# A change to a kernel

A Trainium2 kernel in raw Bass. Each change is traced through the code before it is run; then its result is given, and at the end why.

## The inputs

From the reference program:

~~~python
kernel_name = 'mk_prb_d1_jaxref_r4_b26716'
_drawn_inputs = setup_inputs
def setup_inputs(seed: int=0):
    np.random.seed(seed)
    _w = jnp.asarray
    def _L0_attn_setup():
        import jax, jax.numpy as jnp
        import numpy as np
        import math
        D_MODEL = 512
        NUM_HEADS = 16
        HEAD_DIM = D_MODEL // NUM_HEADS
        key = jax.random.key(seed)
        k_x, k_wqkv, k_bqkv, k_wo, k_bo = jax.random.split(key, 5)
        B, S = (2, 512)
        scale = 1.0 / math.sqrt(D_MODEL)
        return {'x': jax.random.normal(k_x, (B, S, D_MODEL), dtype=jnp.float32), 'w_qkv': jax.random.normal(k_wqkv, (3 * D_MODEL, D_MODEL), dtype=jnp.float32) * scale, 'b_qkv': jax.random.normal(k_bqkv, (3 * D_MODEL,), dtype=jnp.float32) * 0.01, 'w_out': jax.random.normal(k_wo, (D_MODEL, D_MODEL), dtype=jnp.float32) * scale, 'b_out': jax.random.normal(k_bo, (D_MODEL,), dtype=jnp.float32) * 0.01}
    _L0_attn_in = _L0_attn_setup()
    def _L0_ffn_setup():
        import jax, jax.numpy as jnp
        import numpy as np
        HIDDEN = 512
        INTER = 1408
        B, S = (2, 512)
        def _ternary(key, shape):
            return jax.random.randint(key, shape, -1, 2).astype(jnp.float32)
        key = jax.random.key(seed)
        ks = jax.random.split(key, 7)
        x = jax.random.normal(ks[0], (B, S, HIDDEN), dtype=jnp.float32)
        gate_w = _ternary(ks[1], (INTER, HIDDEN))
        up_w = _ternary(ks[2], (INTER, HIDDEN))
        down_w = _ternary(ks[3], (HIDDEN, INTER))
        gate_s = jax.random.uniform(ks[4], (INTER,), minval=0.01, maxval=0.1, dtype=jnp.float32)
        up_s = jax.random.uniform(ks[5], (INTER,), minval=0.01, maxval=0.1, dtype=jnp.float32)
        down_s = jax.random.uniform(ks[6], (HIDDEN,), minval=0.01, maxval=0.1, dtype=jnp.float32)
        return {'x': x, 'gate_w': gate_w, 'up_w': up_w, 'down_w': down_w, 'gate_s': gate_s, 'up_s': up_s, 'down_s': down_s}
    _L0_ffn_in = _L0_ffn_setup()
    _d = {'L0_attn_x': _L0_attn_in['x'], 'L0_attn_w_qkv': _L0_attn_in['w_qkv'], 'L0_attn_b_qkv': _L0_attn_in['b_qkv'], 'L0_attn_w_out': _L0_attn_in['w_out'], 'L0_attn_b_out': _L0_attn_in['b_out'], 'L0_ffn_gate_w': _L0_ffn_in['gate_w'], 'L0_ffn_up_w': _L0_ffn_in['up_w'], 'L0_ffn_down_w': _L0_ffn_in['down_w'], 'L0_ffn_gate_s': _L0_ffn_in['gate_s'], 'L0_ffn_up_s': _L0_ffn_in['up_s'], 'L0_ffn_down_s': _L0_ffn_in['down_s']}
    _x0 = _d['L0_attn_x']
    _d['L0_attn_x'] = jax.random.normal(jax.random.fold_in(jax.random.key(seed), 1), (16, 512, 512), dtype=_x0.dtype)
    del _x0
    return _d
def setup_inputs(seed=0):
    import zlib
    import numpy as np
    out = dict(_drawn_inputs(seed))
    spreads = {}
    factors = {'L0_attn_b_qkv': 8.0, 'L0_attn_b_out': 8.0}
    for name, (base, spread) in spreads.items():
        noise = np.random.default_rng([zlib.crc32(name.encode()), seed]).standard_normal(out[name].shape)
        drawn = base * np.exp(spread * noise) if base else spread * noise
        out[name] = jnp.asarray(drawn.astype(out[name].dtype))
    for name, factor in factors.items():
        out[name] = (out[name] * factor).astype(out[name].dtype)
    return out
~~~

## The kernel

This version passes the check below. Parts that the changes do not touch are left out, as marked.

~~~python
from contextlib import ExitStack
import math
import concourse.bass as bass
from concourse import mybir
F32 = mybir.dt.float32
F16 = mybir.dt.float16
I32 = mybir.dt.int32
ALU = mybir.AluOpType
ACT = mybir.ActivationFunctionType
AX = mybir.AxisListType.X
ABSMAX = bass.bass_isa.ReduceOp.absmax
P = 128
B, S, D = 16, 512, 512
H, HD = 16, 32
FF = 1408
EPS = 1e-5
DC = D // P
TT = S // P
NT = FF // P
QK = 2 * D // P
E3 = 3 * D
HG = P // HD
KQ = 3 * HD
MROWS = 2
KS_ROWS = KQ + MROWS
MSCALE = 1024.0
BIGHALF = 32768.0
OW = 66
HSHIFT = 2.0 ** -7
# ... lines 30 to 36 stand in the diff
    qk_hi=QK, v_hi=TT, max_stored=H, exp_done=H, p_hi=H, o_lo_part=H, tanh_done=NT, h_hi=NT,
    attn_t_done=DC, x_t_done=DC,
    qk_lo=QK, v_biased=TT, v_lo=TT, block_max=4 * H, max_hi=H, max_lo=H, gated=NT, hidden=NT, h_lo=NT,
    o_recip=H, o_sum=H, o_norm=H, o_hi=H, o_lo=H,
# ... lines 41 to 60 stand in the diff
            return ctx.enter_context(nc.sbuf_tensor(name, shape, dt))
        weights = sb("weights", [P, 2 * (DC * (E3 + D + 2 * FF) + NT * D)], F16)
# ... lines 63 to 69 stand in the diff
        ident = sb("ident", [P, P], F16)
        big_ident = sb("big_ident", [P, P], F16)
        future = sb("future", [P, P], F16)
        bqk = sb("bqk", [P, QK])
        gs = sb("gs", [P, NT])
        us = sb("us", [P, NT])
        tanh_scale = sb("tanh_scale", [P, NT])
        h_scale = sb("h_scale", [P, NT])
# ... lines 78 to 81 left out
        cst = sb("cst", [P, 8])
# ... lines 83 to 89 left out
        minus_max = sb("minus_max", [P, TT])
        max_hl = sb("max_hl", [P, TT, 2], F16)
        o_lo_sb = sb("o_lo_sb", [P, TT, HD])
        o_tmp = sb("o_tmp", [P, TT, HD])
        l_recip = sb("l_recip", [P, TT])
        ps = ctx.enter_context(nc.psum_tensor("ps", [P, 8, 512], F32))
        ps_flat = ps[:, :, :].rearrange("p b n -> p (b n)")
# ... lines 97 to 99 left out
        o_ht = o_p + n_p
        o_oh = o_ht + n_h
        def area(offset, n):
            return arena[:, offset:offset + n]
        ks = area(o_ks, n_stack).rearrange("p (s n) -> p s n", s=H)
        qs = area(o_qs, n_stack).rearrange("p (s n) -> p s n", s=H)
        vv = area(o_vv, n_v).rearrange("p (k h w) -> p k h w", k=TT, h=H)
        p32 = [area(o_p + 2 * PW * i, 2 * PW).bitcast(F32) for i in range(2)]
        p32_blocks = [area(o_p + 2 * PW * i, 2 * 3 * 512).bitcast(F32)
                      .rearrange("p (a n) -> p a n", a=3)[:, :, 0:P] for i in range(2)]
# ... lines 110 to 116 stand in the diff
        res = area(o_vv, 2 * TT * D).bitcast(F32).rearrange("p (t n) -> p t n", t=TT)
        x_in = area(o_p, 2 * TT * D).bitcast(F32).rearrange("p (t n) -> p t n", t=TT)
        x_hl = area(o_p + 2 * TT * D, 2 * TT * D).rearrange("p (w t n) -> p w t n", w=2, t=TT)
        sizes = [DC * E3, DC * D, DC * FF, DC * FF, NT * D]
# ... lines 121 to 124 left out
        wqkv, wout, wgate, wup, wdown = [[wview(i, w, c) for w in range(2)]
                                         for i, c in enumerate([DC, DC, DC, DC, NT])]
# ... lines 127 to 130 left out
        sem = {n: ctx.enter_context(nc.semaphore(n)) for n in PER}
        weights_loaded = [ctx.enter_context(nc.semaphore(f"weights_loaded{i}")) for i in range(5)]
        smalls_loaded = ctx.enter_context(nc.semaphore("smalls_loaded"))
        matrix_max = ctx.enter_context(nc.semaphore("matrix_max"))
        max_reduced = ctx.enter_context(nc.semaphore("max_reduced"))
        scales_done = ctx.enter_context(nc.semaphore("scales_done"))
        w_hi_done = ctx.enter_context(nc.semaphore("w_hi_done"))
        w_lo_done = ctx.enter_context(nc.semaphore("w_lo_done"))
# ... lines 139 to 145 stand in the diff
        N_SCALES_ALL = 14
        N_CONSTS = 8
        @block.sync
        def _(sp):
# ... lines 150 to 156 left out
            ]):
                sp.dma_start(dst, src, allow_slow_non_contiguous=True).then_inc(smalls_loaded, 16)
            for i in PREP:
                if i == 4:
                    sp.wait_ge(w_lo_done, 1)
                sp.dma_start(staged[i].rearrange("p (c n) -> p c n", c=chunks[i]),
                             sources[i].rearrange("(c p) n -> p c n", p=P)).then_inc(weights_loaded[i], 16)
# ... lines 164 to 176 stand in the diff
                for t in range(TT):
                    sp.dma_start(res[:, t, :], x[b].rearrange("(t p) n -> p t n", p=P)[:, t, :])\
                      .then_inc(sem["res_loaded"], 16)
                for t in range(TT):
                    sp.wait_ge(sem["out_added"], at(b, "out_added", t + 1))
                    sp.dma_start(out[b].rearrange("(t p) n -> p t n", p=P)[:, t, :], res[:, t, :])\
                      .then_inc(sem["out_stored"], 16)
# ... lines 184 to 187 left out
            sp.wait_ge(sem["out_stored"], B * PER["out_stored"])
        @block.tensor
        def _(pe):
            def mm(o, l, r, start, stop):
                return nc.tensor.matmul(o, lhsT=l, rhs=r, start=start, stop=stop, skip_group_check=True)
# ... lines 193 to 209 left out
            gu_has_lo = pe.value_load(lo_flag[0:1, 0:1].bitcast(I32))
            down_has_lo = pe.value_load(lo_flag[0:1, 1:2].bitcast(I32))
            def three(o, wts, rhs_of, wsl, n):
                for k, (a, v) in enumerate([(0, 0), (1, 0), (0, 1)]):
# ... lines 214 to 250 stand in the diff
                    for n, (qts) in enumerate([(3,), (0, 2), (1,)]):
                        if n == 2 and s > 0:
                            pe.wait_ge(sem["exp_done"], at(b, "exp_done", s))
                        for qt in qts:
                            bank, col = AOFF[qt]
                            w = (qt + 1) * P
                            mm(ps[:, bank, col:col + w], qs[0:KQ, s, qt * P:(qt + 1) * P],
                               ks[0:KQ, s, 0:w], True, False)
                            last = mm(ps[:, bank, col + w - P:col + w], big_ident[:, :], future[:, :], False, True)
                        last.then_inc(sem["max_scores_ready"], 1)
                def max_rows(s):
                    pe.wait_ge(sem["max_lo"], at(b, "max_lo", s + 1))
                    for qt in range(TT):
                        last = mm(ps[0:MROWS, 3, qt * P:(qt + 1) * P], max_hl[:, qt, :], ident[:, :], True, True)
                    last.then_inc(sem["max_rows_ready"], 1)
                def scores(s):
                    pe.wait_ge(sem["max_stored"], at(b, "max_stored", s + 1))
                    for kt in (0, 1, 3, 2):
                        w = S - kt * P
                        last = mm(ps_flat[:, POFF[kt]:POFF[kt] + w], ks[0:KS_ROWS, s, kt * P:(kt + 1) * P],
# ... lines 271 to 277 stand in the diff
                    else:
                        pe.wait_ge(sem["o_sum"], at(b, "o_sum", s))
                    pe.wait_ge(sem["p_lo"], at(b, "p_lo", s + 1))
                    for qt in range(TT):
                        for kt in range(qt + 1):
                            cols = slice(POFF[kt] + (qt - kt) * P, POFF[kt] + (qt - kt + 1) * P)
                            mm(ps[:, 5, qt * OW:(qt + 1) * OW], ph[s % 2][:, cols], vv[:, kt, h, :], kt == 0, False)
# ... lines 285 to 328 stand in the diff
                    pe.wait_ge(sem["hidden"], at(b, "hidden", NT))
                    for c in range(DC):
                        for w in range(2):
                            for t in range(TT):
                                last = nc.tensor.transpose(
# ... lines 334 to 336 left out
                def project(t):
                    pe.wait_ge(sem["ffn_scaled"], at(b, "ffn_scaled", t + 1))
                    if t == 0:
                        pe.wait_ge(sem["attn_t_done"], at(b, "attn_t_done", DC))
                    toks = slice(t * P, (t + 1) * P)
                    for k, (a, v) in enumerate([(0, 0), (1, 0), (0, 1)]):
                        for c in range(DC):
# ... lines 344 to 353 stand in the diff
                if not last_row:
                    turn_x(b + 1)
                project(2)
# ... lines 357 to 362 left out
        def _(act):
            act.wait_ge(scales_done, N_SCALES)
            for n, i in enumerate(PREP):
                if i == 4:
                    act.wait_ge(scales_done, 2 * N_SCALES)
                nc.scalar.activation(weights[:, offs[i]:offs[i] + sizes[i]], staged[i], ACT.Copy,
                                     scale=inv[:, i:i + 1]).then_inc(w_hi_done, 1)
            act.wait_ge(scales_done, N_SCALES_ALL)
            def keep_x(b, first):
                if not first:
                    act.wait_ge(sem["up_ready"], at(b - 1, "up_ready", NT))
                for c in range(DC):
                    act.wait_ge(sem["x_turned"], at(b, "x_turned", c + 1))
                    nc.scalar.copy(x_t[:, c, :, :].rearrange("p w n -> p (w n)"),
# ... lines 377 to 432 stand in the diff
                        act.wait_ge(sem["scores_ready"], at(b, "scores_ready", H))
                    nc.scalar.copy(o_t[:, c, :, :].rearrange("p w n -> p (w n)"),
                                   ps[:, 4 + c, :].bitcast(F16)).then_inc(sem["attn_t_done"], 1)
                if not last_row:
# ... lines 437 to 442 left out
        def _(dve):
# ... lines 444 to 507 left out
                dve.wait_ge(sem["x_loaded"], at(b, "x_loaded", 16))
# ... lines 509 to 515 left out
            def normalise(b, t):
                dve.wait_ge(sem["ln_rstd"], at(b, "ln_rstd", 1))
                v.tensor_scalar(x_in[:, t, :], x_in[:, t, :], moments[:, t, 0:1], rstd[:, t:t + 1],
                                ALU.subtract, ALU.mult).then_inc(sem["ln_norm"], 1)
                dve.wait_ge(sem["ln_norm"], at(b, "ln_norm", t + 1))
                v.tensor_copy(x_hl[:, 0, t, :], x_in[:, t, :]).then_inc(sem["ln_hi"], 1)
                dve.wait_ge(sem["ln_hi"], at(b, "ln_hi", t + 1))
                v.tensor_tensor(x_hl[:, 1, t, :], x_in[:, t, :], x_hl[:, 0, t, :], ALU.subtract)\
                    .then_inc(sem["ln_lo"], 1)
            layernorm(0, True)
# ... lines 526 to 593 stand in the diff
                                           in1=ffn_out[:, t, :], op0=ALU.mult, op1=ALU.add)\
                        .then_inc(sem["both_added"], 1)
                    dve.wait_ge(sem["both_added"], at(b, "both_added", t + 1))
                    dve.wait_ge(sem["x_plus_bias"], at(b, "x_plus_bias", t + 1))
# ... lines 598 to 614 stand in the diff
                    combine(t)
            row(0, False)
            with dve.Fori(1, B - 1) as b:
                row(b, False)
            row(B - 1, True)
        @block.gpsimd
        def _(pool):
# ... lines 622 to 649 left out
                    pool.wait_ge(sem["out_stored"], at(b - 1, "out_stored", 16 * TT))
                edge = vv[:, :, :, HD:HD + 2].rearrange("p k h w -> p (k h) w")
                pool.wait_ge(sem["x_t_done"], at(b, "x_t_done", DC)).then_inc(wait_over["pool"], 1)
# ... lines 653 to 658 left out
                    g.tensor_tensor(pl[s % 2], p32[s % 2], ph[s % 2], ALU.subtract).then_inc(sem["p_lo"], 1)
# ... lines 660 to 663 left out
                        pool.wait_ge(sem["exp_done"], at(b, "exp_done", s + 1)).then_inc(wait_over["pool"], 1)
# ... lines 665 to 673 left out
                    pool.wait_ge(sem["res_loaded"], at(b, "res_loaded", 16 * TT))
# ... lines 675 to 679 left out
            row(B - 1, True)
def kernel(L0_attn_x, L0_attn_w_qkv, L0_attn_b_qkv, L0_attn_w_out, L0_attn_b_out, L0_ffn_gate_w, L0_ffn_up_w,
           L0_ffn_down_w, L0_ffn_gate_s, L0_ffn_up_s, L0_ffn_down_s):
# ... lines 683 to 689 stand in the diff
        "gate_t": np.asarray(L0_ffn_gate_w).T, "up_t": np.asarray(L0_ffn_up_w).T,
        "down_t": np.asarray(L0_ffn_down_w).T,
# ... lines 692 to 699 left out
~~~

## The check

Each version is built for the chip and then run in the instruction-level simulator with its race detector on. The run must end, and the outputs must be finite and agree with the reference within bounds. A version can fail by a data race, a semaphore race, a deadlock, NaN or inf, wrong values, a read of memory that it has not written, or a refusal by the build. The simulator fills memory that was never written with NaN and refuses most reads of bytes that still belong to an earlier tile.

## Change 1, to the kernel above

~~~diff
--- before.py
+++ after.py
@@ -30,7 +30,30 @@
 PW = 1280
 POFF = [0, 512, 1024, 896]
 AOFF = [(4, 0), (2, 256), (4, 128), (3, 0)]
-N_STACK_DMA = 12
+PARTS = dict(v=3, q=3, k=3, g=2, u=2)
+QK_BEFORE = {1: 1, 3: 2, 5: 3}
+ITEMS = [("v", 2), ("v", 3)]
+for f in range(NT):
+    if f in QK_BEFORE:
+        ITEMS += [("q", QK_BEFORE[f]), ("k", QK_BEFORE[f])]
+    ITEMS += [("g", f), ("u", f)]
+STEPS = range(-1, H + 1)
+PLACES = {-1: (3, 3, 2)} | {s: (2, 1, 1) for s in range(H - 1)}
+def lay_out():
+    parts = [(n, k) for n, (kind, _) in enumerate(ITEMS) for k in range(PARTS[kind])]
+    placed, ends = {}, {}
+    for step, counts in PLACES.items():
+        for place, count in enumerate(counts):
+            placed[step, place], parts = parts[:count], parts[count:]
+            for n, k in placed[step, place]:
+                if k == PARTS[ITEMS[n][0]] - 1:
+                    ends.setdefault((step, place), []).append(n)
+    assert not parts
+    return placed, ends
+PLACED, ENDS = lay_out()
+def qk_count(kind, t):
+    return 2 * t + (kind == "k") + 1
+STACK_DMAS = 6
 PER = dict(
     qk_ready=QK, v_ready=TT, max_scores_ready=3 * H, max_rows_ready=H, scores_ready=H, pv_ready=H,
     gate_ready=NT, up_ready=NT, down_ready=TT, proj_ready=TT, attn_turned=DC, x_turned=DC,
@@ -41,20 +64,14 @@
     ffn_scaled=TT, both_added=TT, out_added=TT,
     ln_stats=TT, ln_moments=TT, ln_vareps=1, ln_norm=TT, ln_hi=TT, ln_lo=TT, ln_rstd=1,
     masked=H, p_lo=H, ones_set=1, x_plus_bias=TT,
-    q_stacked=16 * N_STACK_DMA, k_stacked=16 * N_STACK_DMA, x_loaded=16, res_loaded=16 * TT,
+    stacked0=16 * STACK_DMAS * DC, stacked1=16 * STACK_DMAS * DC, stacked2=16 * STACK_DMAS * DC,
+    stacked3=16 * STACK_DMAS * DC, x_loaded=16, res_loaded=16 * TT,
     out_stored=16 * TT,
 )
 LN_SEMS = {"ln_stats", "ln_moments", "ln_vareps", "ln_norm", "ln_hi", "ln_lo", "ln_rstd", "x_loaded",
            "x_turned", "x_t_done"}
 def at(b, name, n):
     return b * PER[name] + n
-def gate_step(f):
-    return -1 + (f * H) // NT
-STEPS = range(-1, H + 1)
-GATE_AT = {gate_step(f): f for f in range(NT)}
-UP_AT = {gate_step(f) + 1: f for f in range(NT)}
-def head_of(slot):
-    return (slot % DC) * HG + slot // DC
 def block_program(nc, x, w_qkv_t, b_qkv, w_out_t, b_out, gate_t, up_t, down_t, gate_s, up_s, down_s, out):
     with ExitStack() as ctx:
         def sb(name, shape, dt=F32):
@@ -63,7 +80,8 @@
         x_t = sb("x_t", [P, DC, 2, S], F16)
         n_stack, n_v, n_p, n_h, n_o = H * S, TT * H * OW, 8 * PW, 2 * NT * S, 2 * TT * D
         arena = sb("arena", [P, 2 * n_stack + n_v + n_p + n_h + n_o], F16)
-        hidden_tmp = sb("hidden_tmp", [P, S])
+        stage = sb("stage", [P, 2, 2, 2, S], F16)
+        hidden_tmp = sb("hidden_tmp", [P, 2, S])
         bout_bc = sb("bout_bc", [P, D])
         downs_bc = sb("downs_bc", [P, D])
         bv_bc = sb("bv_bc", [P, D])
@@ -110,7 +128,6 @@
         ph = [area(o_p + 4 * PW + PW * i, PW) for i in range(2)]
         pl = [area(o_p + 6 * PW + PW * i, PW) for i in range(2)]
         h_t = area(o_ht, n_h).rearrange("p (w i n) -> p w i n", w=2, i=NT)
-        stage = area(o_ht, 4 * DC * S).rearrange("p (s w t n) -> p s w t n", s=2, w=2, t=DC)
         o_hl = area(o_oh, n_o).rearrange("p (w t n) -> p w t n", w=2, t=TT)
         o_t = area(o_qs, 2 * DC * S).rearrange("p (c w n) -> p c w n", c=DC, w=2)
         ffn_out = area(o_qs + 2 * DC * S, 2 * TT * D).bitcast(F32).rearrange("p (t n) -> p t n", t=TT)
@@ -139,7 +156,7 @@
         lo_found = ctx.enter_context(nc.semaphore("lo_found"))
         flags_done = ctx.enter_context(nc.semaphore("flags_done"))
         consts_done = ctx.enter_context(nc.semaphore("consts_done"))
-        wait_over = {e: ctx.enter_context(nc.semaphore(f"wait_over_{e}")) for e in ("dve", "pool")}
+        wait_over = {e: ctx.enter_context(nc.semaphore(f"wait_over_{e}")) for e in ("dve", "pool", "sp")}
         block = ctx.enter_context(nc.Block())
         PREP = [0, 2, 3, 1, 4]
         N_SCALES = 3
@@ -164,13 +181,20 @@
             sp.wait_ge(w_lo_done, 5)
             sp.dma_start(x_in, x[0].rearrange("(t p) n -> p t n", p=P)).then_inc(sem["x_loaded"], 16)
             def row(b, last):
-                for side, (dst, name) in enumerate([(qs, "q_stacked"), (ks, "k_stacked")]):
-                    sp.wait_ge(sem["qk_lo"], at(b, "qk_lo", DC * (side + 1)))
+                for t in range(DC):
                     for j in range(HG):
-                        for g in range(3):
-                            part = [(0, 0, 1), (0, 1, 0)][side][g]
-                            sp.dma_start(dst[g * HD:(g + 1) * HD, j * DC:(j + 1) * DC, :],
-                                         stage[j * HD:(j + 1) * HD, side, part, :, :]).then_inc(sem[name], 16)
+                        name = f"stacked{j}"
+                        if t:
+                            sp.wait_ge(sem[name], at(b, name, 16 * STACK_DMAS * t)).then_inc(wait_over["sp"], 1)
+                        for side, dst in enumerate([qs, ks]):
+                            if j == 0:
+                                sp.wait_ge(sem["qk_lo"], at(b, "qk_lo", 2 * t + side + 1))\
+                                  .then_inc(wait_over["sp"], 1)
+                            for g in range(3):
+                                part = [(0, 0, 1), (0, 1, 0)][side][g]
+                                sp.dma_start(dst[g * HD:(g + 1) * HD, t * HG + j, :],
+                                             stage[j * HD:(j + 1) * HD, t % 2, side, part, :])\
+                                  .then_inc(sem[name], 16)
                 sp.wait_ge(sem["pv_ready"], at(b, "pv_ready", H))
                 if not last:
                     sp.dma_start(x_in, x[b + 1].rearrange("(t p) n -> p t n", p=P)).then_inc(sem["x_loaded"], 16)
@@ -214,37 +238,74 @@
                     for c in range(n):
                         last = mm(o, wts[a][:, c, wsl], rhs_of(v, c), k == 0 and c == 0, k == 2 and c == n - 1)
                 return last
-            def ffn_in(o, wts, i):
-                cols = slice(i * P, (i + 1) * P)
-                for c in range(DC):
-                    mm(o, wts[0][:, c, cols], x_t[:, c, 0, :], c == 0, False)
-                with pe.If(gu_has_lo != 0):
+            def row(b, first, last_row):
+                def qk_part(bank, kind, t, k):
+                    a, v = [(0, 0), (1, 0), (0, 1)][k]
+                    col = (t + (DC if kind == "k" else 0)) * P
                     for c in range(DC):
-                        mm(o, wts[1][:, c, cols], x_t[:, c, 0, :], False, False)
-                for c in range(DC):
-                    last = mm(o, wts[0][:, c, cols], x_t[:, c, 1, :], False, c == DC - 1)
-                return last
-            def row(b, first, last_row):
-                for n in range(QK):
-                    if n == 0:
-                        pe.wait_ge(sem["x_t_done"], at(b, "x_t_done", DC))
-                    if n < 4 and not first:
+                        last = mm(ps[:, bank, :], wqkv[a][:, c, col:col + P], x_t[:, c, v, :],
+                                  k == 0 and c == 0, k == 2 and c == DC - 1)
+                    if k == 2:
+                        last.then_inc(sem["qk_ready"], 1)
+                def v_part(bank, t, k):
+                    a, v = [(0, 0), (1, 0), (0, 1)][k]
+                    for c in range(DC):
+                        last = mm(ps[:, bank, :], x_t[:, c, v, t * P:(t + 1) * P], wqkv[a][:, c, 2 * D:E3],
+                                  k == 0 and c == 0, k == 2 and c == DC - 1)
+                    if k == 2:
+                        last.then_inc(sem["v_ready"], 1)
+                def ffn_part(bank, wts, f, k, name):
+                    cols = slice(f * P, (f + 1) * P)
+                    for c in range(DC):
+                        last = mm(ps[:, bank, :], wts[0][:, c, cols], x_t[:, c, k, :], k == 0 and c == 0,
+                                  k == 1 and c == DC - 1)
+                    if k == 1:
+                        last.then_inc(sem[name], 1)
+                    else:
+                        with pe.If(gu_has_lo != 0):
+                            for c in range(DC):
+                                mm(ps[:, bank, :], wts[1][:, c, cols], x_t[:, c, 0, :], False, False)
+                def bank_read(n):
+                    if n < 2:
+                        return
+                    kind, i = ITEMS[n - 2]
+                    if kind == "v":
+                        pe.wait_ge(sem["v_biased"], at(b, "v_biased", i + 1))
+                    elif kind == "g":
+                        pe.wait_ge(sem["gated"], at(b, "gated", i + 1))
+                    elif kind == "u":
+                        pe.wait_ge(sem["hidden"], at(b, "hidden", i + 1))
+                    else:
+                        pe.wait_ge(sem["qk_lo"], at(b, "qk_lo", qk_count(kind, i)))
+                def fill(step, place):
+                    for n, k in PLACED.get((step, place), []):
+                        kind, i = ITEMS[n]
+                        bank = 6 + n % 2
+                        if k == 0:
+                            bank_read(n)
+                        if kind == "v":
+                            v_part(bank, i, k)
+                        elif kind in "qk":
+                            qk_part(bank, kind, i, k)
+                        elif kind == "g":
+                            ffn_part(bank, wgate, i, k, "gate_ready")
+                        else:
+                            ffn_part(bank, wup, i, k, "up_ready")
+                pe.wait_ge(sem["x_t_done"], at(b, "x_t_done", DC))
+                for n, kind in enumerate("qk"):
+                    if not first:
                         pe.wait_ge(sem["both_added"], at(b - 1, "both_added", n + 1))
-                    if n >= 4:
-                        pe.wait_ge(sem["qk_lo"], at(b, "qk_lo", n - 3))
-                    three(ps[:, n % 4, :], wqkv, lambda v, c: x_t[:, c, v, :], slice(n * P, (n + 1) * P), DC)\
-                        .then_inc(sem["qk_ready"], 1)
-                for t in range(TT):
-                    for k, (a, v) in enumerate([(0, 0), (1, 0), (0, 1)]):
-                        for c in range(DC):
-                            last = mm(ps[:, 4 + t, :], x_t[:, c, v, t * P:(t + 1) * P],
-                                      wqkv[a][:, c, 2 * D:E3], k == 0 and c == 0, k == 2 and c == DC - 1)
-                    last.then_inc(sem["v_ready"], 1)
+                    for k in range(3):
+                        qk_part(n, kind, 0, k)
+                for t in range(2):
+                    for k in range(3):
+                        v_part(4 + t, t, k)
                 def scores_for_max(s):
+                    name = f"stacked{s % HG}"
+                    pe.wait_ge(sem[name], at(b, name, 16 * STACK_DMAS * (s // HG + 1)))
                     if s == 0:
-                        pe.wait_ge(sem["q_stacked"], at(b, "q_stacked", 16 * N_STACK_DMA))
-                        pe.wait_ge(sem["k_stacked"], at(b, "k_stacked", 16 * N_STACK_DMA))
-                        pe.wait_ge(sem["qk_lo"], at(b, "qk_lo", QK))
+                        if not first:
+                            pe.wait_ge(sem["both_added"], at(b - 1, "both_added", 4))
                         pe.wait_ge(sem["v_biased"], at(b, "v_biased", 1))
                     else:
                         pe.wait_ge(sem["max_stored"], at(b, "max_stored", s))
@@ -271,7 +332,7 @@
                                   qs[0:KS_ROWS, s, kt * P:S], True, True)
                     last.then_inc(sem["scores_ready"], 1)
                 def values(s):
-                    h = head_of(s)
+                    h = s
                     if s == 0:
                         pe.wait_ge(sem["v_lo"], at(b, "v_lo", TT))
                         pe.wait_ge(sem["ones_set"], at(b, "ones_set", 1))
@@ -285,44 +346,33 @@
                             last = mm(ps[:, 5, qt * OW:qt * OW + HD + 2], pl[s % 2][:, cols],
                                       vv[:, kt, h, 0:HD + 2], False, kt == qt)
                     last.then_inc(sem["pv_ready"], 1)
-                for step in STEPS:
+                for step in STEPS[:-2]:
                     nxt, val = step + 1, step - 1
-                    if nxt < H:
-                        scores_for_max(nxt)
-                    if step in UP_AT:
-                        f = UP_AT[step]
-                        if f == 0:
-                            pe.wait_ge(sem["v_biased"], at(b, "v_biased", TT))
-                        else:
-                            pe.wait_ge(sem["hidden"], at(b, "hidden", f))
-                        ffn_in(ps[:, 7, :], wup, f).then_inc(sem["up_ready"], 1)
-                    if nxt < H:
-                        max_rows(nxt)
+                    scores_for_max(nxt)
+                    fill(step, 0)
+                    max_rows(nxt)
+                    fill(step, 1)
+                    scores(nxt)
                     if 0 <= val:
                         values(val)
-                    if nxt < H:
-                        scores(nxt)
-                    if step in GATE_AT:
-                        f = GATE_AT[step]
-                        if f == 0:
-                            pe.wait_ge(sem["v_biased"], at(b, "v_biased", TT))
-                        else:
-                            pe.wait_ge(sem["gated"], at(b, "gated", f))
-                        ffn_in(ps[:, 6, :], wgate, f).then_inc(sem["gate_ready"], 1)
+                    fill(step, 2)
                 def down(t):
                     if t == 0:
-                        pe.wait_ge(sem["h_hi"], at(b, "h_hi", NT))
-                        pe.wait_ge(sem["h_lo"], at(b, "h_lo", NT))
+                        pe.wait_ge(sem["h_lo"], at(b, "h_lo", NT - 1))
                         pe.wait_ge(sem["exp_done"], at(b, "exp_done", H))
                         pe.wait_ge(sem["max_stored"], at(b, "max_stored", H))
                     toks = slice(t * P, (t + 1) * P)
-                    for i in range(NT):
-                        mm(ps[:, t, :], h_t[:, 0, i, toks], wdown[0][:, i, :], i == 0, False)
-                    with pe.If(down_has_lo != 0):
-                        for i in range(NT):
-                            mm(ps[:, t, :], h_t[:, 0, i, toks], wdown[1][:, i, :], False, False)
-                    for i in range(NT):
-                        last = mm(ps[:, t, :], h_t[:, 1, i, toks], wdown[0][:, i, :], False, i == NT - 1)
+                    groups = [range(NT - 1), range(NT - 1, NT)] if t == 0 else [range(NT)]
+                    for tiles in groups:
+                        if NT - 1 in tiles:
+                            pe.wait_ge(sem["h_lo"], at(b, "h_lo", NT))
+                        for i in tiles:
+                            mm(ps[:, t, :], h_t[:, 0, i, toks], wdown[0][:, i, :], i == 0, False)
+                        with pe.If(down_has_lo != 0):
+                            for i in tiles:
+                                mm(ps[:, t, :], h_t[:, 0, i, toks], wdown[1][:, i, :], False, False)
+                        for i in tiles:
+                            last = mm(ps[:, t, :], h_t[:, 1, i, toks], wdown[0][:, i, :], False, i == NT - 1)
                     last.then_inc(sem["down_ready"], 1)
                 def turn_attention():
                     pe.wait_ge(sem["o_lo"], at(b, "o_lo", H))
@@ -344,10 +394,12 @@
                             last = mm(ps[:, t, :], o_t[:, c, v, toks], wout[a][:, c, :],
                                       k == 0 and c == 0, k == 2 and c == DC - 1)
                     last.then_inc(sem["proj_ready"], 1)
+                values(H - 2)
                 down(0)
+                values(H - 1)
                 down(1)
+                down(2)
                 turn_attention()
-                down(2)
                 down(3)
                 project(0)
                 project(1)
@@ -377,56 +429,75 @@
                                    ps[:, 4 + c, :].bitcast(F16)).then_inc(sem["x_t_done"], 1)
             keep_x(0, True)
             def row(b, last_row):
-                for n in range(QK):
-                    act.wait_ge(sem["qk_ready"], at(b, "qk_ready", n + 1))
-                    nc.scalar.activation(stage[:, n // DC, 0, n % DC, :], ps[:, n % 4, :], ACT.Identity,
-                                         bias=bqk[:, n:n + 1]).then_inc(sem["qk_hi"], 1)
-                if not (isinstance(b, int) and b == 0):
-                    act.wait_ge(sem["out_stored"], at(b - 1, "out_stored", 16 * TT))
-                for t in range(TT):
+                def qk_hi(bank, kind, t):
+                    n = qk_count(kind, t)
+                    act.wait_ge(sem["qk_ready"], at(b, "qk_ready", n))
+                    tile = t + (DC if kind == "k" else 0)
+                    nc.scalar.activation(stage[:, t % 2, int(kind == "k"), 0, :], ps[:, bank, :], ACT.Identity,
+                                         bias=bqk[:, tile:tile + 1]).then_inc(sem["qk_hi"], 1)
+                def v_hi(t):
                     act.wait_ge(sem["v_biased"], at(b, "v_biased", t + 1))
-                    nc.scalar.copy(vv[:, t, :, 0:HD], hidden_tmp[:, :].rearrange("p (h d) -> p h d", h=H))\
+                    if t == 0 and not (isinstance(b, int) and b == 0):
+                        act.wait_ge(sem["out_stored"], at(b - 1, "out_stored", 16 * TT))
+                    nc.scalar.copy(vv[:, t, :, 0:HD], hidden_tmp[:, t % 2, :].rearrange("p (h d) -> p h d", h=H))\
                         .then_inc(sem["v_hi"], 1)
+                def tanh(bank, f):
+                    act.wait_ge(sem["gate_ready"], at(b, "gate_ready", f + 1))
+                    if f < 2:
+                        act.wait_ge(sem["v_lo"], at(b, "v_lo", TT - 1 + f))
+                    else:
+                        act.wait_ge(sem["h_lo"], at(b, "h_lo", f - 1))
+                    nc.scalar.activation(hidden_tmp[:, f % 2, :], ps[:, bank, :], ACT.Tanh,
+                                         scale=tanh_scale[:, f:f + 1]).then_inc(sem["tanh_done"], 1)
+                def h_hi(f):
+                    act.wait_ge(sem["hidden"], at(b, "hidden", f + 1))
+                    nc.scalar.copy(h_t[:, 0, f, :], hidden_tmp[:, f % 2, :]).then_inc(sem["h_hi"], 1)
+                def first_read(step, place):
+                    for n in ENDS.get((step, place), []):
+                        kind, i = ITEMS[n]
+                        if kind in "qk":
+                            qk_hi(6 + n % 2, kind, i)
+                        elif kind == "g":
+                            tanh(6 + n % 2, i)
+                def second_read(step, place):
+                    for n in ENDS.get((step, place), []):
+                        kind, i = ITEMS[n]
+                        if kind == "v":
+                            v_hi(i)
+                        elif kind == "u":
+                            h_hi(i)
+                qk_hi(0, "q", 0)
+                qk_hi(1, "k", 0)
+                v_hi(0)
+                v_hi(1)
                 for step in STEPS:
                     nxt, val = step + 1, step - 1
+                    first_read(step - 1, 2)
                     if 0 <= step < H:
                         act.wait_ge(sem["masked"], at(b, "masked", step + 1))
                         if step >= 2:
                             act.wait_ge(sem["pv_ready"], at(b, "pv_ready", step - 1))
                         nc.scalar.copy(ph[step % 2], p32[step % 2]).then_inc(sem["p_hi"], 1)
-                    if step - 1 in GATE_AT:
-                        f = GATE_AT[step - 1]
-                        act.wait_ge(sem["gate_ready"], at(b, "gate_ready", f + 1))
-                        if f == 0:
-                            act.wait_ge(sem["v_lo"], at(b, "v_lo", TT))
-                        else:
-                            act.wait_ge(sem["h_lo"], at(b, "h_lo", f))
-                        nc.scalar.activation(hidden_tmp[:, :], ps[:, 6, :], ACT.Tanh,
-                                             scale=tanh_scale[:, f:f + 1]).then_inc(sem["tanh_done"], 1)
+                    first_read(step, 0)
+                    second_read(step - 1, 2)
                     if nxt < H:
                         act.wait_ge(sem["max_rows_ready"], at(b, "max_rows_ready", nxt + 1))
                         nc.scalar.copy(qs[KQ:KS_ROWS, nxt, :], ps[0:MROWS, 3, :]).then_inc(sem["max_stored"], 1)
+                    second_read(step, 0)
+                    first_read(step, 1)
+                    if nxt < H:
+                        act.wait_ge(sem["scores_ready"], at(b, "scores_ready", nxt + 1))
+                        if nxt >= 2:
+                            act.wait_ge(sem["p_lo"], at(b, "p_lo", nxt - 1))
+                        nc.scalar.activation(p32[nxt % 2], ps_flat[:, 0:PW], ACT.Exp,
+                                             scale=cst[:, 0:1]).then_inc(sem["exp_done"], 1)
                     if 0 <= val:
                         act.wait_ge(sem["pv_ready"], at(b, "pv_ready", val + 1))
                         if val:
                             act.wait_ge(sem["o_sum"], at(b, "o_sum", val))
                         nc.scalar.copy(o_lo_sb[:, :, :], ps[:, 5, 0:TT * OW].rearrange(
                             "p (t w) -> p t w", t=TT)[:, :, HD + 2:OW]).then_inc(sem["o_lo_part"], 1)
-                    if nxt < H:
-                        act.wait_ge(sem["scores_ready"], at(b, "scores_ready", nxt + 1))
-                        if nxt >= 2:
-                            act.wait_ge(sem["p_lo"], at(b, "p_lo", nxt - 1))
-                        elif not (isinstance(b, int) and b == 0) or nxt == 0:
-                            act.wait_ge(sem["x_t_done"], at(b, "x_t_done", DC))
-                        nc.scalar.activation(p32[nxt % 2], ps_flat[:, 0:PW], ACT.Exp,
-                                             scale=cst[:, 0:1]).then_inc(sem["exp_done"], 1)
-                    if step in UP_AT:
-                        f = UP_AT[step]
-                        act.wait_ge(sem["hidden"], at(b, "hidden", f + 1))
-                        if f == 0:
-                            act.wait_ge(sem["k_stacked"], at(b, "k_stacked", 16 * N_STACK_DMA))
-                            act.wait_ge(sem["q_stacked"], at(b, "q_stacked", 16 * N_STACK_DMA))
-                        nc.scalar.copy(h_t[:, 0, f, :], hidden_tmp[:, :]).then_inc(sem["h_hi"], 1)
+                    second_read(step, 1)
                 for c in range(DC):
                     act.wait_ge(sem["attn_turned"], at(b, "attn_turned", c + 1))
                     if c == 0:
@@ -526,68 +597,110 @@
             for t in range(TT):
                 normalise(0, t)
             def row(b, last_row):
-                for n in range(QK):
-                    dve.wait_ge(sem["qk_hi"], at(b, "qk_hi", n + 1))
-                    v.scalar_tensor_tensor(out=stage[:, n // DC, 1, n % DC, :], in0=ps[:, n % 4, :],
-                                           scalar=bqk[:, n:n + 1], in1=stage[:, n // DC, 0, n % DC, :],
+                def qk_lo(bank, kind, t):
+                    n = qk_count(kind, t)
+                    dve.wait_ge(sem["qk_hi"], at(b, "qk_hi", n))
+                    tile = t + (DC if kind == "k" else 0)
+                    v.scalar_tensor_tensor(out=stage[:, t % 2, int(kind == "k"), 1, :], in0=ps[:, bank, :],
+                                           scalar=bqk[:, tile:tile + 1],
+                                           in1=stage[:, t % 2, int(kind == "k"), 0, :],
                                            op0=ALU.add, op1=ALU.subtract).then_inc(sem["qk_lo"], 1)
-                for t in range(TT):
+                def v_bias(bank, t):
                     dve.wait_ge(sem["v_ready"], at(b, "v_ready", t + 1))
-                    if t:
-                        dve.wait_ge(sem["v_lo"], at(b, "v_lo", t))
-                    v.tensor_tensor(hidden_tmp[:, :], ps[:, 4 + t, :], bv_bc[:, :], ALU.add)\
+                    if t >= 2:
+                        dve.wait_ge(sem["v_lo"], at(b, "v_lo", t - 1))
+                    v.tensor_tensor(hidden_tmp[:, t % 2, :], ps[:, bank, :], bv_bc[:, :], ALU.add)\
                         .then_inc(sem["v_biased"], 1)
+                def v_lo(t):
                     dve.wait_ge(sem["v_hi"], at(b, "v_hi", t + 1))
-                    v.tensor_tensor(vv[:, t, :, HD + 2:OW], hidden_tmp[:, :].rearrange("p (h d) -> p h d", h=H),
+                    v.tensor_tensor(vv[:, t, :, HD + 2:OW],
+                                    hidden_tmp[:, t % 2, :].rearrange("p (h d) -> p h d", h=H),
                                     vv[:, t, :, 0:HD], ALU.subtract).then_inc(sem["v_lo"], 1)
-                for step in STEPS:
+                def gated(bank, f):
+                    dve.wait_ge(sem["tanh_done"], at(b, "tanh_done", f + 1))
+                    v.scalar_tensor_tensor(out=hidden_tmp[:, f % 2, :], in0=hidden_tmp[:, f % 2, :], scalar=1.0,
+                                           in1=ps[:, bank, :], op0=ALU.add, op1=ALU.mult).then_inc(sem["gated"], 1)
+                def hidden(bank, f):
+                    dve.wait_ge(sem["gated"], at(b, "gated", f + 1))
+                    dve.wait_ge(sem["up_ready"], at(b, "up_ready", f + 1))
+                    v.scalar_tensor_tensor(out=hidden_tmp[:, f % 2, :], in0=hidden_tmp[:, f % 2, :],
+                                           scalar=h_scale[:, f:f + 1], in1=ps[:, bank, :], op0=ALU.mult,
+                                           op1=ALU.mult).then_inc(sem["hidden"], 1)
+                def h_lo(f):
+                    dve.wait_ge(sem["h_hi"], at(b, "h_hi", f + 1))
+                    v.tensor_tensor(h_t[:, 1, f, :], hidden_tmp[:, f % 2, :], h_t[:, 0, f, :], ALU.subtract)\
+                        .then_inc(sem["h_lo"], 1)
+                def first_read(step, place):
+                    for n in ENDS.get((step, place), []):
+                        kind, i = ITEMS[n]
+                        bank = 6 + n % 2
+                        if kind == "v":
+                            v_bias(bank, i)
+                        elif kind in "qk":
+                            qk_lo(bank, kind, i)
+                        elif kind == "g":
+                            gated(bank, i)
+                        else:
+                            hidden(bank, i)
+                def second_read(step, place):
+                    for n in ENDS.get((step, place), []):
+                        kind, i = ITEMS[n]
+                        if kind == "v":
+                            v_lo(i)
+                        elif kind == "u":
+                            h_lo(i)
+                def row_max(s):
+                    for n, qts in enumerate([(3,), (0, 2), (1,)]):
+                        dve.wait_ge(sem["max_scores_ready"], at(b, "max_scores_ready", 3 * s + n + 1))
+                        for qt in qts:
+                            bank, col = AOFF[qt]
+                            v.tensor_reduce(minus_max[:, qt:qt + 1], ps[:, bank, col:col + (qt + 1) * P], AX,
+                                            ALU.max, negate=True).then_inc(sem["block_max"], 1)
+                    dve.wait_ge(sem["block_max"], at(b, "block_max", 4 * s + 4))
+                    v.tensor_scalar(max_hl[:, :, 0], minus_max[:, :], 1.0 / MSCALE, None, ALU.mult)\
+                        .then_inc(sem["max_hi"], 1)
+                    dve.wait_ge(sem["max_hi"], at(b, "max_hi", s + 1))
+                    v.scalar_tensor_tensor(out=max_hl[:, :, 1], in0=minus_max[:, :], scalar=1.0 / MSCALE,
+                                           in1=max_hl[:, :, 0], op0=ALU.mult, op1=ALU.subtract)\
+                        .then_inc(sem["max_lo"], 1)
+                def attention_out(h):
+                    o_ps = ps[:, 5, 0:TT * OW].rearrange("p (t w) -> p t w", t=TT)
+                    cols = slice(h * HD, (h + 1) * HD)
+                    dve.wait_ge(sem["o_lo_part"], at(b, "o_lo_part", h + 1))
+                    v.reciprocal(l_recip[:, :], o_ps[:, :, HD]).then_inc(sem["o_recip"], 1)
+                    v.tensor_tensor(o_tmp[:, :, :], o_ps[:, :, 0:HD], o_lo_sb[:, :, :], ALU.add)\
+                        .then_inc(sem["o_sum"], 1)
+                    dve.wait_ge(sem["o_sum"], at(b, "o_sum", h + 1))
+                    v.tensor_tensor(o_tmp[:, :, :], o_tmp[:, :, :],
+                                    l_recip[:, :].unsqueeze(2).to_broadcast([P, TT, HD]), ALU.mult)\
+                        .then_inc(sem["o_norm"], 1)
+                    dve.wait_ge(sem["o_norm"], at(b, "o_norm", h + 1))
+                    v.tensor_copy(o_hl[:, 0, :, cols], o_tmp[:, :, :]).then_inc(sem["o_hi"], 1)
+                    dve.wait_ge(sem["o_hi"], at(b, "o_hi", h + 1))
+                    v.tensor_tensor(o_hl[:, 1, :, cols], o_tmp[:, :, :], o_hl[:, 0, :, cols], ALU.subtract)\
+                        .then_inc(sem["o_lo"], 1)
+                    dve.wait_ge(sem["o_lo"], at(b, "o_lo", h + 1))
+                qk_lo(0, "q", 0)
+                qk_lo(1, "k", 0)
+                for t in range(2):
+                    v_bias(4 + t, t)
+                for t in range(2):
+                    v_lo(t)
+                for step in STEPS[:-2]:
                     nxt, val = step + 1, step - 1
-                    if nxt < H:
-                        for n, qts in enumerate([(3,), (0, 2), (1,)]):
-                            dve.wait_ge(sem["max_scores_ready"], at(b, "max_scores_ready", 3 * nxt + n + 1))
-                            for qt in qts:
-                                bank, col = AOFF[qt]
-                                v.tensor_reduce(minus_max[:, qt:qt + 1], ps[:, bank, col:col + (qt + 1) * P], AX,
-                                                ALU.max, negate=True).then_inc(sem["block_max"], 1)
-                        dve.wait_ge(sem["block_max"], at(b, "block_max", 4 * nxt + 4))
-                        v.tensor_scalar(max_hl[:, :, 0], minus_max[:, :], 1.0 / MSCALE, None, ALU.mult)\
-                            .then_inc(sem["max_hi"], 1)
-                        dve.wait_ge(sem["max_hi"], at(b, "max_hi", nxt + 1))
-                        v.scalar_tensor_tensor(out=max_hl[:, :, 1], in0=minus_max[:, :], scalar=1.0 / MSCALE,
-                                               in1=max_hl[:, :, 0], op0=ALU.mult, op1=ALU.subtract)\
-                            .then_inc(sem["max_lo"], 1)
-                    if step in UP_AT:
-                        f = UP_AT[step]
-                        dve.wait_ge(sem["tanh_done"], at(b, "tanh_done", f + 1))
-                        v.scalar_tensor_tensor(out=hidden_tmp[:, :], in0=hidden_tmp[:, :], scalar=1.0,
-                                               in1=ps[:, 6, :], op0=ALU.add, op1=ALU.mult).then_inc(sem["gated"], 1)
-                        dve.wait_ge(sem["gated"], at(b, "gated", f + 1))
-                        dve.wait_ge(sem["up_ready"], at(b, "up_ready", f + 1))
-                        v.scalar_tensor_tensor(out=hidden_tmp[:, :], in0=hidden_tmp[:, :],
-                                               scalar=h_scale[:, f:f + 1], in1=ps[:, 7, :], op0=ALU.mult,
-                                               op1=ALU.mult).then_inc(sem["hidden"], 1)
+                    first_read(step - 1, 2)
+                    second_read(step - 1, 1)
+                    row_max(nxt)
+                    first_read(step, 0)
+                    second_read(step - 1, 2)
+                    first_read(step, 1)
+                    second_read(step, 0)
                     if 0 <= val:
-                        h = head_of(val)
-                        o_ps = ps[:, 5, 0:TT * OW].rearrange("p (t w) -> p t w", t=TT)
-                        cols = slice(h * HD, (h + 1) * HD)
-                        dve.wait_ge(sem["o_lo_part"], at(b, "o_lo_part", val + 1))
-                        v.reciprocal(l_recip[:, :], o_ps[:, :, HD]).then_inc(sem["o_recip"], 1)
-                        v.tensor_tensor(o_tmp[:, :, :], o_ps[:, :, 0:HD], o_lo_sb[:, :, :], ALU.add)\
-                            .then_inc(sem["o_sum"], 1)
-                        dve.wait_ge(sem["o_sum"], at(b, "o_sum", val + 1))
-                        v.tensor_tensor(o_tmp[:, :, :], o_tmp[:, :, :],
-                                        l_recip[:, :].unsqueeze(2).to_broadcast([P, TT, HD]), ALU.mult)\
-                            .then_inc(sem["o_norm"], 1)
-                        dve.wait_ge(sem["o_norm"], at(b, "o_norm", val + 1))
-                        v.tensor_copy(o_hl[:, 0, :, cols], o_tmp[:, :, :]).then_inc(sem["o_hi"], 1)
-                        dve.wait_ge(sem["o_hi"], at(b, "o_hi", val + 1))
-                        v.tensor_tensor(o_hl[:, 1, :, cols], o_tmp[:, :, :], o_hl[:, 0, :, cols], ALU.subtract)\
-                            .then_inc(sem["o_lo"], 1)
-                        dve.wait_ge(sem["o_lo"], at(b, "o_lo", val + 1))
-                    if step in UP_AT:
-                        dve.wait_ge(sem["h_hi"], at(b, "h_hi", f + 1))
-                        v.tensor_tensor(h_t[:, 1, f, :], hidden_tmp[:, :], h_t[:, 0, f, :], ALU.subtract)\
-                            .then_inc(sem["h_lo"], 1)
+                        attention_out(val)
+                first_read(H - 2, 2)
+                second_read(H - 2, 1)
+                second_read(H - 2, 2)
+                attention_out(H - 2)
                 def combine(t):
                     dve.wait_ge(sem["proj_ready"], at(b, "proj_ready", t + 1))
                     v.scalar_tensor_tensor(out=ffn_out[:, t, :], in0=ps[:, t, :], scalar=cst[:, 1:2],
@@ -598,17 +711,19 @@
                     v.tensor_tensor(res[:, t, :], res[:, t, :], ffn_out[:, t, :], ALU.add)\
                         .then_inc(sem["out_added"], 1)
                 for t in range(TT):
+                    if t == 3 and not last_row:
+                        for i in range(TT):
+                            normalise(b + 1, i)
                     dve.wait_ge(sem["down_ready"], at(b, "down_ready", t + 1))
                     if t == 0:
                         dve.wait_ge(sem["scores_ready"], at(b, "scores_ready", H))
                     v.scalar_tensor_tensor(out=ffn_out[:, t, :], in0=ps[:, t, :], scalar=cst[:, 2:3],
                                            in1=downs_bc[:, :], op0=ALU.mult, op1=ALU.mult)\
                         .then_inc(sem["ffn_scaled"], 1)
-                    if t == 1 and not last_row:
+                    if t == 0:
+                        attention_out(H - 1)
+                    if t == 2 and not last_row:
                         layernorm(b + 1, False)
-                if not last_row:
-                    for t in range(TT):
-                        normalise(b + 1, t)
                 for t in range(TT):
                     if t == 0:
                         dve.wait_ge(sem["ffn_scaled"], at(b, "ffn_scaled", TT))
@@ -683,7 +798,7 @@
     import numpy as np
     import concourse.bacc as bacc
     from concourse.bass_utils import run_bass_kernel_spmd
-    nc = bacc.Bacc("TRN2", target_bir_lowering=False, num_devices=1)
+    nc = bacc.Bacc("TRN2", target_bir_lowering=False, num_devices=1, dynamic_dma_scratch_size=2048)
     arrays = {
         "x": L0_attn_x, "w_qkv_t": np.asarray(L0_attn_w_qkv).T, "b_qkv": L0_attn_b_qkv,
         "w_out_t": np.asarray(L0_attn_w_out).T, "b_out": L0_attn_b_out,
~~~

### Trace

1. Hunks in order.
 - Constants: `N_STACK_DMA` becomes `STACK_DMAS = 6`; `ITEMS`, `PLACES`, `lay_out`, `qk_count` are added.
 - `PER`: `q_stacked`/`k_stacked` become `stacked0..3`; `gate_step`, `GATE_AT`, `UP_AT`, `head_of` go.
 - SBUF: `stage` becomes its own tensor [P,2,2,2,S]; `hidden_tmp` gets two slots; `wait_over["sp"]` is new.
 - SP: stacking runs per tile t and per j.
 - PE: q/k tiles 1..3, v tiles 2..3 and the gate/up work are spread over steps in banks 6 and 7; `down(0)` is split and moved before `values(H-1)`.
 - ACT and DVE: matching `first_read`/`second_read`; exp before the `o_lo_sb` copy; an exp wait on `x_t_done` goes; the layer norm moves.
 - Builder: `dynamic_dma_scratch_size=2048`.

2. Does `assert not parts` hold? Parts: v 2*3=6, q/k 6*3=18, g/u 22*2=44, total 68. Places: 8 + 15*4 = 68. It holds. `STEPS[:-2]` is -1..14, covering every key.

3. Space, bytes per partition. Weights 50176*2=100352; x_t 8192; arena 46208*2=92416; stage 8192; hidden_tmp 4096; three broadcasts 6144; ident, big_ident and future 768; bqk and four small rows 208; cst 32; minus_max, max_hl, o_lo_sb, o_tmp, l_recip 1072. Sum 221472, plus omitted tensors. The old sum was 211232 within about 208 KiB (224 KiB less 16 KiB scratch, as the Trainium skill's SBUF page gives), so the omitted ones take at most about 1,600. New worst case about 223,100, against 229376-2048=227328. It fits. All printed DMAs are issued on SP, which needs no software descriptor ring; Pool's omitted lines cannot be checked.

4. Head order. Tile t, partitions j*32.., go to slot `t * HG + j`, which is head 4t+j; `values` uses `h = s`, and DVE's `attention_out` has `cols` start at h*HD. Each (t,j) gets 2*3 DMAs, so +96 on `stacked{j}`. PE for s=0 waits `stacked0`>=96, for s=5 `stacked1`>=192, for s=15 `stacked3`>=384. These match.

5. Can rounds mix on `stacked{j}`? For t>=1 SP waits `16 * STACK_DMAS * t` before issuing. For t=0 of the next row there is no such wait, but SP has passed `pv_ready` H, and PE reached that only after waiting all four at 384. The DMA page's warning about two transfers filling one count is met, since each wait is for the full count of the rounds up to the one it needs, and SP issues no later round on that semaphore before that count is reached.

6. Placement by hand. Step -1: v2 | v3 | g0. Step 0: u0 | q1 | q1. Step 1: q1,k1 | k1 | k1. Step 2: g1 | u1 | u1. Step 4: q2,q2 | q2 | k2. k2 ends at (5,0), q3 at (8,0), k3 at (8,2). Step 14: g10 | u10 | u10. Tile 1 is needed at `scores_for_max(4)`, step 3; tile 2 at step 7; tile 3 at step 11. All are ready earlier.

7. Is `stage[t % 2]` overwritten while DMAs still read it? `qk_hi` waits only `qk_ready`. For q2, its last matmul is in step 4; by then PE has waited `stacked0..3`>=96 (s=0..3, steps -1..2). For q3 in step 8, PE has waited 192 for s=4..7 (steps 3..6). The next row's q0 follows the waits for s=8..11. Order reaches ACT through `qk_ready`, then DVE through `qk_hi`.

8. PSUM banks 6 and 7. Items come in pairs, so v2, q, g use 6 and v3, k, u use 7. `bank_read(n)` waits for item n-2: g0 waits `v_biased` 3, u0 4, q1 `gated` 1, k1 `hidden` 1, g1 `qk_lo` 3, u1 `qk_lo` 4. n<2 is covered by `x_t_done` DC, as ACT's copies of banks 4..7 end there. Different banks' open groups do not disturb each other's bits.

9. Banks 0..5. Banks 0,1 at row start wait `both_added` 1,2; banks 2,3 wait `both_added` 4. Bank 4 waits `v_biased` 1. Scores into banks 0,1 follow `stacked0`, which implies `qk_lo` 2. Bank 5 for `values(0)` follows `v_lo` TT. Early `down(0)` on bank 0 has `exp_done` H; `down(3)` on bank 3 has `max_stored` H.

10. `hidden_tmp` slots. `v_bias(2)` waits `v_lo` 1; tanh(0) waits `v_lo` 3, which is v2 in slot 0; tanh(1) waits 4; tanh(10) waits `h_lo` 9, meaning f=8. Could ACT and DVE run their counts in different order? ends give v3 (-1,1), u0 (0,0), u1 (2,2), u3 (6,0), u4 (7,0), u10 (14,2); both engines take these ascending.

11. Deadlock, first trips. DVE step -1: row_max(0), v_bias(2), v_bias(3), v_lo(2). ACT: max copy, v_hi(2), exp(0), v_hi(3). PE g0 needs v_bias(2): available. Step 0: ACT tanh(0) needs v_lo(2), done; DVE gated(0), v_lo(3), row_max(1), hidden(0), h_lo(0); ACT h_hi(0) stands before exp(1). No cycle.

12. Middle and last. Step 4: DVE hidden(2) first, PE k2 waits it; `qk_lo` of q2 before g3 in step 5. At step 9 g5 waits q3, u5 waits k3, read at step 9's start. A pair g at (s,0), u at (s,2), with the next g at (s+1,0): ACT runs tanh(f+1) then h_hi(f), DVE gated(f+1) then h_lo(f); they agree. Tail: u10 ends in PE step 14; DVE hidden(10), ACT step 15 h_hi(10) after `masked` 16 and `pv_ready` 14, DVE h_lo(10), attention_out(14) with `o_lo_part` 15 from ACT step 15. PE `values(14)` does not need h_lo(10); `down(0)` does, then `values(15)` needs `o_sum` 15. DVE attention_out(15) stands after `down_ready` 1 and precedes turn_attention's `o_lo` H. No cycle.

13. `down(0)` split: start only at i=0, stop only at i=10 of the last loop; the second group adds tile 10 after `h_lo` NT. Sums are the same three products.

14. Removed exp wait on `x_t_done`: does p32 overwrite `x_in`/`x_hl` too soon? exp waits `scores_ready`, and PE waited `x_t_done` at row start; ACT itself made those copies after `x_turned`. Closed by `pe.wait_ge(sem["x_t_done"], ...)`.

15. `qs` holds `o_t` and `ffn_out`. The next row's stack DMAs come after SP's waits for every `out_added`, which follow `proj_ready` and the combines. `vv`: `v_hi(0)` waits `out_stored` of b-1 before writing over `res`, and `res` loads follow `pv_ready` H.

16. Moved layernorm at t==2 and normalise at t==3: `x_loaded` follows `pv_ready` H, so ph/pl/p32 are dead. DVE then waits `down_ready` 4; PE's `down(3)` precedes `turn_x`. The omitted body of `layernorm` is unchanged.

17. Weighing: no fault stands in the printed lines. The riskiest new access is the reuse of `stage[t % 2]` with no direct wait; PE's `stacked{s % HG}` wait before q2 closes it. What is left is the reduced scratch and the unseen Pool lines. A pass is the forecast.

Verdict before the run: it passes the check (chance of passing: 85 in 100).

### Result

The version passed the check.

## Why change 1 passed

A near version deadlocked:

~~~text
DeadlockException: Deadlock detected!
simulate(): machine quiescent with 54 timeline(s) still parked — deadlock:
  core 0 I-5171: parked on SemWait { wait: SyncWait { sync_type: semaphore, id: 124, ant_name: Some("v_lo"), wait_mode: sem_ge_imm, wait_value: Some(4), wait_reg: None }, receive_overhead_ns: 8 }
  core 0 I-6202: parked on SemWait { wait: SyncWait { sync_type: semaphore, id: 118, ant_name: Some("tanh_done"), wait_mode: sem_ge_imm, wait_value: Some(1), wait_reg: None }, receive_overhead_ns: 7 }
[cut]
~~~

From that version to this one:

~~~diff
--- before.py
+++ after.py
@@ -445,5 +445,5 @@
                     act.wait_ge(sem["gate_ready"], at(b, "gate_ready", f + 1))
                     if f < 2:
-                        act.wait_ge(sem["v_lo"], at(b, "v_lo", TT))
+                        act.wait_ge(sem["v_lo"], at(b, "v_lo", TT - 1 + f))
                     else:
                         act.wait_ge(sem["h_lo"], at(b, "h_lo", f - 1))
~~~

The tightest place is step 0 of a row, where the last v tile meets the first gate tile. DVE runs `first_read(step - 1, 2)` before `second_read(step - 1, 1)`. Since g0 ends at (-1, 2) and v3 at (-1, 1), that is `gated(bank, 0)` first, waiting for `tanh_done` 1, and `v_lo(3)` only after it.

ACT's `tanh(6, 0)` must therefore not need `v_lo(3)`. The line `at(b, "v_lo", TT - 1 + f)` gives 3 for f = 0. `v_lo(2)` meets that count in step -1. It is also the true hazard, because tanh(0) writes `hidden_tmp[:, 0, :]`, last read by `v_lo(2)`. Tile 3 lives in slot 1, and tanh(1) waits for 4.

The near version had `at(b, "v_lo", TT)`, which is 4. Its message shows I-5171 parked on `v_lo` 4 and I-6202 on `tanh_done` 1. In the printed lines only DVE's gated(0) waits for `tanh_done` 1. The wait for `v_lo` 4 is ACT's tanh(0): PE's `values(0)` has the same wait, but PE stops before it, in step 0, where `max_rows(1)` needs `max_lo` 2, which DVE gives only after gated(0). Each of the two holds back what the other needs. The rule comes from the code: each engine's waits block its own later instructions, and the two-slot reuse needs only the earlier user of the same slot.

The trace in hindsight. The forecast was right. Steps 10 and 11 decided it: count 3 for tanh(0), 4 for tanh(1), and DVE's order "gated(0), v_lo(3), row_max(1)". They did not say that a count of 4 at tanh(0) would close a cycle. Step 12 is false in one detail: "g5 waits q3, u5 waits k3, read at step 9's start". q3 ends at (8, 0), so DVE reads it within step 8; only k3, ending at (8, 2), is read at the start of step 9. No conclusion changes. The byte sum 221472, the 68 parts and the stack counts of 96 recount correctly. Steps 3, 8, 9 and 16 lean partly on left-out lines (other tensors, Pool, the turning code, `layernorm`). The result settles the space and scratch doubt for the build and simulator; the chip was not run.

To carry over. When a scratch buffer gains slots and work on it is reordered across engines, check each wait count against the last user of that same slot, and against whether the producer of that count stands behind this wait's own consumer on the other engine.
